# A change to a kernel

A Trainium2 kernel in Tile. Each change is traced through the code before it is run; then its result is given, and at the end why.

## The inputs

From the reference program:

~~~python
kernel_name = 'mk_conv_attn_hybrid_d4_conv_nchw128_9806b4'
~~~

The reference program's inputs, by name, type and shape:

~~~text
x: float32 [4, 128, 64, 64]
L0_conv_w_value: float32 [128, 128]
L0_conv_b_value: float32 [128]
L0_conv_w_off: float32 [128, 256]
L0_conv_b_off: float32 [256]
L0_conv_w_out: float32 [128, 128]
L0_conv_b_out: float32 [128]
L0_conv_bn_gamma: float32 [128]
L0_conv_bn_beta: float32 [128]
L0_conv_bn_mean: float32 [128]
L0_conv_bn_var: float32 [128]
L1_conv_lin1_w: float32 [128, 128]
L1_conv_lin1_b: float32 [128]
L1_conv_dw_w: float32 [128, 1, 3, 3]
L1_conv_dw_b: float32 [128]
L1_conv_fc_in_w: float32 [128, 32]
L1_conv_mam_in_w: float32 [2, 32, 257]
L1_conv_mam_conv_w: float32 [2, 192, 4]
L1_conv_mam_conv_b: float32 [2, 192]
L1_conv_mam_dt_bias: float32 [2, 1]
L1_conv_mam_A_log: float32 [2, 1]
L1_conv_mam_D: float32 [2, 1]
L1_conv_mam_norm_w: float32 [2, 64]
L1_conv_mam_out_w: float32 [2, 64, 32]
L1_conv_fc_out_w: float32 [32, 128]
L1_conv_bn_g: float32 [128]
L1_conv_bn_b: float32 [128]
L1_conv_conv4_w: float32 [128, 128]
L1_conv_conv4_b: float32 [128]
L2_attn_theta_attn: float32 [8]
L2_attn_phi_ffn: float32 [8]
L2_attn_w1: float32 [2048, 8]
L2_attn_b1: float32 [2048]
L2_attn_w2: float32 [128, 2048]
L2_attn_b2: float32 [128]
L2_attn_gamma1: float32 [128]
L2_attn_beta1: float32 [128]
L2_attn_gamma2: float32 [128]
L2_attn_beta2: float32 [128]
L2_ffn_router_w: float32 [128, 8]
L2_ffn_router_b: float32 [8]
L2_ffn_expert_w: float32 [8, 128, 128]
L2_ffn_expert_b: float32 [8, 128]
L3_attn_W1: float32 [256, 16]
L3_attn_b1: float32 [16]
L3_attn_w2: float32 [16, 1]
L3_attn_b2: float32 [1]
L3_ffn_router_w: float32 [128, 8]
L3_ffn_router_b: float32 [8]
L3_ffn_expert_w: float32 [8, 128, 128]
L3_ffn_expert_b: float32 [8, 128]
~~~

## The kernel

This version passes the check below. Parts that the changes do not touch are left out, as marked.

~~~python
from contextlib import ExitStack
import concourse.bass as bass
import concourse.tile as tile
from concourse import mybir
from concourse.masks import make_identity
from concourse._compat import with_exitstack
F32 = mybir.dt.float32
I32 = mybir.dt.int32
F32R = mybir.dt.float32r
AF = mybir.ActivationFunctionType
ALU = mybir.AluOpType
AX = mybir.AxisListType
PSUM = bass.MemoryType.PSUM
DRAM = bass.MemoryType.DRAM
P = 128
NB = 4
# ... lines 17 to 22 left out
G, KP, CG = 8, 9, 16
GK = G * KP
NE = 8
# ... lines 26 to 46 left out
    at, out = 0, {}
# ... lines 48 to 65 left out
class Kernel:
# ... lines 67 to 91 left out
    def layer0(self):
# ... lines 93 to 97 left out
        TG = 4
        NQS = NR // TG
        NO = 27
        M = TG * G
        TW = HW + 2 * E
        NWO = P + NO * G
        with ExitStack() as outer:
            fp = outer.enter_context(tc.tile_pool(name="d0x", bufs=1))
            over = fp.tile([1, 1], I32, name="over")
            with ExitStack() as ctx:
# ... lines 108 to 111 left out
                qp = ctx.enter_context(tc.tile_pool(name="d0q", bufs=2))
# ... lines 113 to 151 left out
                above = cp.tile([P, P], F32, name="above")
# ... lines 153 to 180 left out
                slot = cp.tile([P, NB * NR], F32, name="slot")
# ... lines 182 to 197 left out
                oms = [dram.tile([P, NO * M], F32, name=f"oms{i}") for i in range(NB * NQS)]
# ... lines 199 to 233 left out
                    bn = cp.tile([P, NWO], F32R, name="bn", bufs=2)
                    nc.vector.scalar_tensor_tensor(bn, bs[:, 0], self.ident[:, 1:2], bs[:, 1], ALU.mult, ALU.add)
                    wn = cp.tile([P, NWO], F32, name="wn", bufs=2)
                    nc.vector.tensor_scalar(wn, w, rstd, None, ALU.mult)
                    maps[n] = (wn, bn)
                for _ in statistics(0, nc):
                    pass
                nc = InOrder(tc)
                def stream(n, q):
                    xs = X[:, n * L:(n + 1) * L].rearrange("p (h t x) -> p t h x", h=2, t=NR)
                    return xs[:, TG * q:TG * (q + 1)]
                def tile_order(z):
                    return z.rearrange("p (t h x) -> p t h x", t=TG, h=2)
                def columns(n, q):
                    return slice(n * NR + TG * q, n * NR + TG * (q + 1))
                def tents(om, m, r):
                    D = 2 * r + 1
                    o = om[:, 0:18 * m]
                    tent = wp.tile([P, D, 18 * m], F32, name=f"tent{r}", tag="tent")
                    ab = wp.tile([P, 18 * m], F32, name=f"ab{r}", tag="t0")
                    for d in range(-r, r + 1):
                        if abs(d) == r:
                            k = R2 + r - 1
                            nc.scalar.activation(tent[:, d + r, :], o, AF.Relu, bias=shift[:, k:k + 1],
                                                 scale=float(d // r))
                        else:
                            nc.scalar.activation(ab, o, AF.Abs, bias=shift[:, d + R2:d + R2 + 1])
                            nc.scalar.activation(tent[:, d + r, :], ab, AF.Relu, bias=self.ones[:, 0:1],
                                                 scale=-1.0)
                    return tent
                def near(i):
                    mask = read[i][:, 18 * M:27 * M].rearrange("p (j t g) -> p j t g", j=KP, t=TG)
                    masks = wp.tile([P, KP, TG, G], F32, name="masks")
                    for k in range(TG):
                        nc.scalar.activation(masks[:, :, k, :], mask[:, :, k, :], AF.Copy,
                                             scale=fine[:, i * TG + k:i * TG + k + 1])
                    return masks.rearrange("p j t g -> p (j t g)")
                def weights(mask, tent, wt, m, r):
                    D = 2 * r + 1
                    N = 2 * r + 3
                    ty = tent[:, :, 9 * m:]
                    nc.vector.tensor_tensor(ty, ty, mask.unsqueeze(1).to_broadcast([P, D, 9 * m]), ALU.mult)
                    C = 3 * m
                    Q = wp.tile([P, D, N, C], F32, name=f"Q{r}", tag="Q")
                    def product(out, kx, d0, d1):
                        sh = [P, D, d1 - d0, C]
                        nc.vector.tensor_tensor(
                            out, tent[:, :, 9 * m + kx * C:9 * m + (kx + 1) * C].unsqueeze(2).to_broadcast(sh),
                            tent[:, d0:d1, kx * C:(kx + 1) * C].unsqueeze(1).to_broadcast(sh), ALU.mult)
                    def add(out, a, b):
                        nc.vector.tensor_tensor(out, a, b, ALU.add)
                    product(Q[:, :, 0:D, :], 0, 0, D)
                    product(Q[:, :, D:N, :], 2, D - 2, D)
                    yield
                    t0 = wp.tile([P, D, D, C], F32, name=f"t0{r}", tag="t0")
                    product(t0, 1, 0, D)
                    add(Q[:, :, 1:D + 1, :], Q[:, :, 1:D + 1, :], t0)
                    t1 = wp.tile([P, D, D - 2, C], F32, name=f"t1{r}", tag="t0")
                    product(t1, 2, 0, D - 2)
                    add(Q[:, :, 2:D, :], Q[:, :, 2:D, :], t1)
                    yield
                    wv = wt.rearrange("p s u m -> p u s m")
                    def at(d0, d1, ky):
                        return Q[:, d0:d1, :, ky * m:(ky + 1) * m]
                    nc.scalar.copy(wv[:, 0], at(0, 1, 0)[:, 0])
                    nc.scalar.copy(wv[:, D + 1], at(D - 1, D, 2)[:, 0])
                    add(wv[:, 1:D], at(1, D, 0), at(0, D - 1, 1))
                    add(wv[:, D], at(D - 1, D, 1)[:, 0], at(D - 2, D - 1, 2)[:, 0])
                    add(wv[:, 2:D], wv[:, 2:D], at(0, D - 2, 2))
                    yield
                def which(a):
                    return a // NQS, (a - 1) % NQS
                ordered, mapped, staged, marks, rare = {}, {}, {}, {}, {}
                def order(a):
                    n, q = which(a)
                    xr = qp.tile([P, TG, P], F32, name="xr")
                    nc.scalar.copy(xr.rearrange("p t (h x) -> p t h x", h=2), stream(n, q))
                    ordered[a] = xr
                def project(a, k):
                    n, q = which(a)
                    wn, bn = maps[n]
                    if k == 0:
                        staged[a] = (qp.tile([P, TG, P], F32, name="vb"),
                                     qp.tile([P, NO + 1, TG, G], F32, name="omw"))
                    vb, om = staged[a]
                    ps = pp.tile([P, 512], F32, name="psp", tag="pp")
                    nc.tensor.matmul(ps[:, 0:NWO], ordered[a][:, k, :], wn, start=True, stop=False)
                    nc.tensor.matmul(ps[:, 0:NWO], onesr, bn, start=False, stop=True)
                    mapped[a, k] = ps
                def evict(a, k):
                    n, q = which(a)
                    vb, om = staged[a]
                    ps = mapped.pop((a, k))
                    nc.scalar.copy(om[:, 0:NO, k, :], ps[:, P:NWO].rearrange("p (j g) -> p j g", g=G))
                    nc.scalar.copy(vb[:, k, :], ps[:, 0:P])
                    if k == TG - 1:
                        nc.scalar.copy(om[:, NO], place[:, TG * q:TG * q + TG].unsqueeze(2)
                                       .to_broadcast([P, TG, G]))
                        for h in range(2):
                            y = E + NR * h + TG * q
                            plain.sync.dma_start(tabs[n][E:E + HW, y:y + TG, :], vb[64 * h:64 * h + 64])
                        plain.sync.dma_start(oms[n * NQS + q], om[:, 0:NO].rearrange("p j t g -> p (j t g)"))
                def flags(a):
                    n, q = which(a)
                    om, ts = staged[a][1], columns(n, q)
                    nc.vector.tensor_reduce(wide[:, ts], om[:, 0:18].rearrange("p j t g -> p t j g"),
                                            AX.XY, ALU.max, apply_absolute_value=True)
                    fl = sm.tile([P, TG], F32, name="fl")
                    nc.vector.tensor_scalar(fl, wide[:, ts], float(R), None, ALU.is_gt)
                    nc.scalar.activation(fine[:, ts], fl, AF.Identity, bias=self.ones[:, 0:1], scale=-1.0)
                    k = a % NQS
                    nc.vector.tensor_tensor_scan(cum[:, n, k, 1:TG + 1], self.ones[:, 0:TG], fl,
                                                 cum[:, n, k, 0:1], ALU.mult, ALU.add)
                    nc.vector.tensor_copy(cum[:, n, k + 1, 0:1], cum[:, n, k, TG:TG + 1])
                    marks[a] = fl
                def rank(a):
                    n, q = which(a)
                    fl, k = marks[a], a % NQS
                    ps = pr_.tile([P, 512], F32, name="psr")
                    nc.tensor.matmul(ps[:, 0:1], tri, cum[:, n, k + 1, 0:1], start=True, stop=False)
                    nc.tensor.matmul(ps[:, 0:1], above, cum[:, n, k, 0:1], start=False, stop=True)
                    rk = sm.tile([P, 1], F32, name="rk")
                    nc.scalar.copy(rk, ps[:, 0:1])
                    nc.vector.scalar_tensor_tensor(slot[:, columns(n, q)], cum[:, n, k, 1:TG + 1], rk, fl,
                                                   ALU.add, ALU.mult)
                def onehot(n, q, name, bufs=1):
                    oh = wp.tile([P, TG, P], F32, name=name, bufs=bufs)
                    for k in range(TG):
                        t = n * NR + TG * q + k
                        nc.scalar.activation(oh[:, k, :], count, AF.Abs, bias=slot[:, t:t + 1], scale=-1.0)
                    nc.scalar.activation(oh, oh, AF.Relu, bias=self.ones[:, 0:1], scale=-1.0)
                    return oh
                def collect(a, oh):
                    n, q = which(a)
                    om = staged[a][1]
                    if a % NQS == 0:
                        rare[n] = pc.tile([P, 512], F32, name="rare")
                    for k in range(TG):
                        nc.tensor.matmul(rare[n][:, 0:(NO + 1) * G], oh[:, k, :], om[:, :, k, :],
                                         start=(a % NQS == 0 and k == 0),
                                         stop=(a % NQS == NQS - 1 and k == TG - 1))
                mended = {}
                def exceptions(n):
                    oc = wp.tile([P, NO + 1, G], F32, name="oc")
                    ocf = oc.rearrange("p j g -> p (j g)")
                    nc.scalar.copy(ocf, rare[n][:, 0:(NO + 1) * G])
                    idx = wp.tile([P, W2], I32, name="idx")
                    nc.vector.tensor_scalar(idx, reach, oc[:, NO, 0:1], None, ALU.add)
                    t = tabs[n]
                    runs = bass.AP(t.tensor, t.offset, [[P, TW * TW], [1, P]])
                    wt = wp.tile([P, W2, W2, G], F32, name="wt2")
                    def gather(s):
                        px = qp.tile([P, W2, P], F32, name="px", bufs=2)
                        nc.gpsimd.indirect_dma_start(
                            out=px.rearrange("p u c -> p (u c)"), out_offset=None, in_=runs,
                            in_offset=bass.IndirectOffsetOnAxis(ap=idx[:, s:s + 1], axis=0))
                        return px
                    near_by = [gather(0), gather(1)]
                    yield
                    tent2 = tents(ocf, G, R2)
                    yield
                    yield from weights(ocf[:, 18 * G:27 * G], tent2, wt, G, R2)
                    ps = None
                    for s in range(W2):
                        px = near_by.pop(0)
                        nc.vector.tensor_tensor(
                            px.rearrange("p u (g c) -> p (u g) c", c=CG),
# ... lines 401 to 428 left out
                        plain.sync.dma_start(v[64 * h:64 * h + 64], tabs[n][x:x + HW, y:y + TG + W - 1, :])
                    moved[s] = v
                products, wts, read = {}, {}, {}
                def fetch(i):
                    om = qp.tile([P, NO * M], F32, name="omr")
                    plain.sync.dma_start(om, oms[i])
                    read[i] = om
                def multiply(i, s):
                    pr = qp.tile([P, W, TG * P], F32, name="pr")
                    v = moved[s]
                    v = bass.AP(v.tensor, v.offset, [list(v.ap[0]), [P, W], [CG, M], [1, CG]])
                    nc.vector.tensor_tensor(
                        pr.rearrange("p u (m c) -> p u m c", c=CG), v,
                        wts[i][:, s].unsqueeze(3).to_broadcast([P, W, M, CG]), ALU.mult)
                    products[s] = pr
                    if i + 1 < NB * NQS:
                        move(i + 1, s)
                sums, turned = {}, {}
                def accumulate(i, s):
                    if s == 0:
                        sums[i] = pa.tile([P, TG * P], F32, name="acc")
                    for u in range(W):
                        for k in range(TG):
                            ks = slice(k * P, (k + 1) * P)
                            nc.tensor.matmul(sums[i][:, ks], products[s][:, u, ks], self.ident, is_transpose=True,
                                             start=(s == 0 and u == 0 and k == 0),
                                             stop=(s == W - 1 and u == W - 1), skip_group_check=True)
                def turn(i):
                    aT = qp.tile([P, TG * P], F32, name="aT", bufs=5)
                    nc.scalar.copy(aT, sums[i])
                    turned[i] = aT
                def spread(i, oh):
                    ps = pt.tile([P, TG * P], F32, name="poh", tag="pt")
                    for k in range(TG):
                        nc.tensor.transpose(ps[:, k * P:(k + 1) * P], oh[:, k, :], self.ident)
                    oT = wp.tile([P, TG * P], F32, name="oT", bufs=1)
                    nc.scalar.copy(oT, ps)
                    return oT
                def finish(i, oT):
                    pO = pt.tile([P, TG * P], F32, name="pO", tag="pt")
                    nc.tensor.matmul(pO, w_out, turned[i], start=True, stop=False)
                    nc.tensor.matmul(pO, mended[i // NQS], oT, start=False, stop=True)
                    sl = wp.tile([P, TG * P], F32, name="sl")
                    nc.scalar.activation(sl, pO, AF.Silu, bias=bbi, scale=bsc)
                    return sl
                def settle(i, sl):
                    xs = stream(*divmod(i, NQS))
                    nc.gpsimd.tensor_tensor(xs, xs, tile_order(sl), ALU.add)
                LAST_R = NB * NQS
                ends = {}
                for n in range(NB):
                    for k, qs in ((5, (0, 1)), (6, (2, 3)), (7, (4, 5)), (8, (6, 7))):
                        ends.setdefault(n * NQS + k, []).extend(n * NQS + q for q in qs)
                extra, stat, tent, wgen, mask = None, None, None, None, None
                order(0)
                before = []
                for r in range(-4, LAST_R + 1):
                    if r < 0:
                        ahead = [2 * (r + 4), 2 * (r + 4) + 1]
                    else:
                        ahead = [r + NQS] if r + NQS < NB * NQS else []
                    nxt = ahead[-1] + 1 if ahead else None
                    if r >= 0 and r % NQS == 1 and r < LAST_R:
                        extra = exceptions(r // NQS)
                    if r == -3:
                        stat = statistics(1, nc)
                    if r >= 0 and r % NQS == 3 and r // NQS + 2 < NB:
                        stat = statistics(r // NQS + 2, nc)
                    live = 0 <= r < LAST_R
                    coming = 0 <= r + 1 < LAST_R
                    if coming and r == -1:
                        for s in range(W):
                            move(0, s)
                    if 0 <= r + 2 < LAST_R:
                        fetch(r + 2)
                    if r == -2:
                        tent, mask = tents(read[0], M, R), near(0)
                    if coming:
                        wts[r + 1] = qp.tile([P, W, W, M], F32, name="wt")
                        wgen = weights(mask, tent, wts[r + 1], M, R)
# ... lines 509 to 521 stand in the diff
                            if k + 1 < W:
                                multiply(r, k + 1)
                        if coming and k < 3:
                            next(wgen)
                        for a in ahead:
                            if k and r >= 0:
                                evict(a, k - 1)
                            if k < TG:
                                if k == 0 and a not in ordered:
                                    order(a)
                                project(a, k)
                                if r < 0:
# ... lines 534 to 539 stand in the diff
                                    rank(a)
                                ohs = [onehot(*divmod(i, NQS), "ohs", 2) for i in fins]
                                left = list(zip(fins, ohs))
                                held = None
                            if k == 2:
                                ohc = [onehot(*which(a), "ohc") for a in before]
                            if k == W - 1:
                                for a, oh in zip(before, ohc):
                                    collect(a, oh)
                        if r > 0:
                            if held is not None:
                                settle(held[0], finish(*held))
                                held = None
                            if k > 0 and left:
                                i, oh = left.pop(0)
                                held = i, spread(i, oh)
                        if k == TG - 1 and nxt is not None and nxt < NB * NQS:
                            order(nxt)
                        if k == W - 1:
                            if 0 <= r + 2 < LAST_R and r >= -1:
                                tent, mask = tents(read[r + 2], M, R), near(r + 2)
                            if coming:
                                multiply(r + 1, 0)
                            for a in ahead:
                                flags(a)
                        if extra is not None:
                            next(extra, None)
                    before = ahead
                nc = plain
                m = cp.tile([P, 2], F32, name="m")
                nc.vector.tensor_reduce(m[:, 0:1], wide, AX.X, ALU.max)
                ps = pr_.tile([P, 512], F32, name="psr")
                nc.tensor.matmul(ps[:, 0:NB], self.ones, cum[:, :, NQS, 0], start=True, stop=True)
                nc.vector.tensor_reduce(m[:, 1:2], ps[:, 0:NB], AX.X, ALU.max)
                nc.vector.tensor_scalar(m[:, 0:1], m[:, 0:1], float(R2), None, ALU.is_le)
                nc.vector.tensor_scalar(m[:, 1:2], m[:, 1:2], float(P), None, ALU.is_le)
                nc.vector.tensor_mul(m[:, 0:1], m[:, 0:1], m[:, 1:2])
                pm = pp.tile([P, 512], F32, name="pm", tag="pp")
                nc.tensor.transpose(pm[0:1, 0:P], m[:, 0:1], self.ident)
                mm = cp.tile([1, 1], F32, name="mm")
                nc.vector.tensor_reduce(mm, pm[0:1, 0:P], AX.X, ALU.min)
                nc.vector.tensor_scalar(over, mm, -1.0, 1.0, ALU.mult, ALU.add)
            flag = nc.values_load(over, skip_runtime_bounds_check_because="0 or 1, and only compared")
            with tc.If(flag > 0):
                self.layer0_gather()
    def layer0_gather(self):
        tc, nc, X = self.tc, self.nc, self.X
        for n in range(NB):
            for h in range(2):
                s = slice(n * L + h * L // 2, n * L + (h + 1) * L // 2)
                nc.sync.dma_start(X[:, s], self.ins["x"][n][:, h * L // 2:(h + 1) * L // 2])
        with ExitStack() as ctx:
            cp = ctx.enter_context(tc.tile_pool(name="l0c", bufs=1))
            sm = ctx.enter_context(tc.tile_pool(name="l0s", bufs=2))
            qp = ctx.enter_context(tc.tile_pool(name="l0q", bufs=3))
            gp = ctx.enter_context(tc.tile_pool(name="l0g", bufs=3))
            ip = ctx.enter_context(tc.tile_pool(name="l0i", bufs=1))
            dram = ctx.enter_context(tc.tile_pool(name="l0d", bufs=1, space=DRAM))
            pt = ctx.enter_context(tc.tile_pool(name="l0pt", bufs=3, space=PSUM))
            po = ctx.enter_context(tc.tile_pool(name="l0po", bufs=2, space=PSUM))
            pd = ctx.enter_context(tc.tile_pool(name="l0pd", bufs=1, space=PSUM))
            w_value = self.load(cp, "w_value", [P, P])
            w_off = self.load(cp, "w_off", [P, G * 32])
            w_out = self.load(cp, "w_out", [P, P])
            w_off27 = w_off.rearrange("p (g j) -> p g j", j=32)[:, :, 0:27]
            b_off = self.row("b_off")
            gm = cp.tile([P, P], F32, name="gm")
            gmv = gm.rearrange("p (g c) -> p g c", c=4)
            nc.gpsimd.memset(gm, 0.25)
            nc.gpsimd.affine_select(out=gmv, in_=gmv, compare_op=ALU.is_ge, fill=0.0, base=0,
                                    pattern=[[-4, 32], [0, 4]], channel_multiplier=1)
            nc.gpsimd.affine_select(out=gmv, in_=gmv, compare_op=ALU.is_ge, fill=0.0, base=3,
                                    pattern=[[4, 32], [0, 4]], channel_multiplier=-1)
            bsc = cp.tile([P, 1], F32, name="bsc")
            bbi = cp.tile([P, 1], F32, name="bbi")
            nc.scalar.activation(bsc, self.col("bn0_v"), AF.Sqrt, bias=self.eps5)
            nc.vector.reciprocal(bsc, bsc)
            nc.vector.tensor_mul(bsc, bsc, self.col("bn0_g"))
            nc.vector.tensor_sub(bbi, self.col("b_out"), self.col("bn0_m"))
            nc.vector.tensor_mul(bbi, bbi, bsc)
# ... lines 620 to 630 left out
            by = cp.tile([P, NT, KP], F32, name="by")
# ... lines 632 to 648 left out
            for n in range(NB):
# ... lines 650 to 677 left out
                for b in range(NQ // P):
# ... lines 679 to 684 left out
                    quad = qp.tile([P, G, 4, CG], F32, name="quad")
# ... lines 686 to 692 left out
                for q in range(NT // TQ):
# ... lines 694 to 741 left out
                    for h in range(TQ // 4):
                        pT = pd.tile([P, 512], F32, name="pT", tag="pT")
                        for v in range(4):
# ... lines 745 to 754 left out
                            acc = qp.tile([P, G, CG], F32, name="acc")
# ... lines 756 to 759 left out
                        aT = qp.tile([P, 512], F32, name="aT", bufs=2)
# ... lines 761 to 763 left out
                        sl = qp.tile([P, 512], F32, name="sl", bufs=2)
# ... lines 765 to 768 left out
    def layer1(self, after):
# ... lines 770 to 776 left out
        with ExitStack() as ctx:
# ... lines 778 to 897 left out
            def project(g, j):
                if j == 0:
                    groups[g] = Group()
                    groups[g].tm = gp.tile([P, GS, 384], F32, name="tm", bufs=4)
                    groups[g].u = sp.tile(sh, F32, name="u", bufs=4)
                q = groups[g]
                ps = mm("pstm")
                psv = ps.rearrange("p (d e) -> p d e", d=2)
                for dr in range(2):
                    nc.tensor.matmul(psv[:, dr, 0:193], s4(g, dr, j), wx[:, dr, 64:257], start=True, stop=True)
                q.pt = psv
# ... lines 909 to 1049 left out
            def within(g, j):
                q = groups[g]
                lm = weighted.pop((g, j))
# ... lines 1053 to 1112 left out
            for G in range(-AHEAD, N + 1):
# ... lines 1114 to 1126 left out
                for j in range(GS):
# ... lines 1128 to 1152 left out
                    if first:
                        project(G + 3, j)
# ... lines 1155 to 1243 left out
    def layer2(self):
# ... lines 1245 to 1248 left out
        with ExitStack() as ctx:
# ... lines 1250 to 1326 left out
            def mapped(name, g, dst, t):
                mean, rstd = st.pop((name, g))
# ... lines 1329 to 1349 left out
            def a_less(g):
                k, c = st.pop(("k", g)), st.pop(("c", g))
# ... lines 1352 to 1354 left out
            def a_products(g):
                a, u = st.pop(("a", g)), st["u", g]
# ... lines 1357 to 1360 left out
            def b_norm(g):
                x1 = st["x1", g] = ap.tile([P, GT, P], F32, name="x1", bufs=4)
                mapped("B", g, x1, st.pop(("u", g)))
# ... lines 1364 to 1372 left out
            def b_spread(g):
                q = st.pop(("q", g))
# ... lines 1375 to 1386 left out
            def turned(g, h):
                st["qT", g, h] = sm.tile([P, 512], F32R, name="qT")
                S.copy(st["qT", g, h], st.pop(("pqt", g, h)))
            def fed(g, h):
                st["ff", g, h] = hp.tile([P, 512], F32, name="ff", bufs=2)
                S.activation(st["ff", g, h], st.pop(("pff", g, h)), AF.Identity, bias=self.col("ffn_b2"))
            def turn_back(g, h):
                ff = st.pop(("ff", g, h))
# ... lines 1395 to 1397 left out
            def d_add(g, h):
                x1 = st["x1", g][:, 4 * h:4 * h + 4, :]
                V.tensor_add(x1, x1, st.pop(("ptt", g, h)))
# ... lines 1401 to 1411 left out
            def d_sum(g):
                u, t = st.pop(("u2", g)), stream(g)
                st.pop(("x1", g)), st.pop(("D", g))
# ... lines 1415 to 1436 left out
            def summed(g, h, m):
                if m == 0:
                    st["pff", g, h] = pf.tile([P, 512], F32, name="pff")
                hids = st.pop(("hid", g, h, m))
# ... lines 1441 to 1534 left out
    def moe(self, layer):
# ... lines 1536 to 1539 left out
        with ExitStack() as ctx:
# ... lines 1541 to 1559 left out
            rank = cp.tile([P, NE], F32, name="rank")
            nc.gpsimd.iota(ri, pattern=[[-1, NE]], base=NE, channel_multiplier=0)
            nc.vector.tensor_copy(rank, ri)
# ... lines 1563 to 1588 left out
            def logits(i):
                n, t0 = SIZES[i], first[i]
                nmr, rstd = st.pop(("norm", i))
# ... lines 1592 to 1615 left out
            def gates(i):
                n = SIZES[i]
                vT, lT = st.pop(("logits", i))
# ... lines 1619 to 1643 left out
                for k in range(2):
# ... lines 1645 to 1647 left out
                    nc.vector.tensor_tensor(one, one, rank.unsqueeze(1).to_broadcast(sh), ALU.mult)
# ... lines 1649 to 1795 left out
    def attention(self):
# ... lines 1797 to 1800 left out
        with ExitStack() as outer:
# ... lines 1802 to 1807 left out
            with ExitStack() as ctx:
# ... lines 1809 to 1891 left out
                    t = bp.tile([P, 512], F32, name=f"{to}{k}" + (f"_{q}" if to == "G" else ""),
                                bufs=1 if to == "G" else 3)
# ... lines 1894 to 1899 left out
                    nc.vector.tensor_reduce(top[:, 8 * n + q, (to == "G") * 2 + k:(to == "G") * 2 + k + 1], t,
                                            AX.X, ALU.max)
# ... lines 1902 to 1909 left out
                def products(block, side, again, before, summed):
                    den = num = None
                    now, new = spaces.pop(0), rp.tile([P, 4, 512], F32, name="r", bufs=RB)
# ... lines 1913 to 1918 left out
                    if before is not None:
                        n0, ib0, parts0, end0, cs0, side0, r0 = before
# ... lines 1921 to 2080 left out
                def step(block, parts=()):
# ... lines 2082 to 2085 left out
                    new_held, new_sum, new = products(block, side, again, waiting.pop(), sums.pop())
# ... lines 2087 to 2096 left out
                for n in range(NB):
                    for ib in range(8):
                        todo = list(blocks(ib))
                        for r, parts in enumerate(todo):
                            step((n, ib, parts, r == len(todo) - 1), plan.pop(k, ()))
# ... lines 2102 to 2219 left out
def _lay_out(np, i):
# ... lines 2221 to 2246 left out
    order = np.r_[128:192, 0:128]
    w4 = np.zeros((4, 32, 2, 257), np.float32)
    t4 = np.zeros((4, 32, 2, 192), np.float32)
    for d in range(2):
        for m in range(4):
            w4[m, :, d, 0:192] = w[d][:, 64:256][:, order]
            t4[m, :, d, :] = taps[d][order, 3 - m if d == 0 else m]
# ... lines 2254 to 2286 left out
~~~

## The check

Each version is built for the chip and then run in the instruction-level simulator with its race detector on. The run must end, and the outputs must be finite and agree with the reference within bounds. A version can fail by a data race, a semaphore race, a deadlock, NaN or inf, wrong values, a read of memory that it has not written, or a refusal by the build. The simulator fills memory that was never written with NaN and refuses most reads of bytes that still belong to an earlier tile. Tile gives a tile its slot at its first write; tiles of one tag take their slots in the order in which the code first writes them, while other ready work may be reordered; a deadlock over slots is found when the kernel is built. The race detector takes semaphore waits and drains, with what follows from them, as order. Queue order serves between TensorE's matmuls and transposes, except in the row-tile case below; on another engine it does not order a compute instruction's write after an earlier compute instruction's read, whatever the distance. It also counts as data races, when nothing orders them, two engines on one PSUM bank and 32-partition quadrant, reads included; two matmuls from different row tiles of one tiling mode into one bank and quadrant; and two Pool instructions in which different Q7 cores both read or both write the same 16 partitions, the cores being counted from each operand's start partition. A wait on an engine's compute instruction covers its earlier compute instructions. Most reads of SBUF or PSUM bytes last written under another tensor's name are refused, padding included.

## Change 1, to the kernel above

~~~diff
--- before.py
+++ after.py
@@ -509,13 +509,7 @@
                     fins = ends.get(r, [])
                     if 1 <= r <= LAST_R:
                         turn(r - 1)
-                    def gathering():
-                        for a in before:
-                            rank(a)
-                        for a in before:
-                            collect(a, onehot(*which(a), "ohc"))
-                    if r <= 0:
-                        gathering()
+                    early = {}
                     for k in range(W):
                         if live:
                             accumulate(r, k)
@@ -534,6 +528,13 @@
                                     evict(a, k)
                         if stat is not None:
                             next(stat, None)
+                        if r <= 0 and before:
+                            for a in before if k == 0 else ():
+                                rank(a)
+                            if k in (2, 4):
+                                collect(before[k // 2 - 1], early.pop(k - 1))
+                            if k in (1, 3):
+                                early[k] = onehot(*which(before[k // 2]), "ohc")
                         if r > 0:
                             if k == 0:
                                 for a in before:
~~~

### Trace

1. The diff in order.
 - Hunk 1 removes `gathering()`, which for `r <= 0` ran `rank(a)` for every `a` in `before`, then `onehot` and `collect` for each, all ahead of the `for k in range(W)` loop. It adds a Python dict, `early = {}`.
 - Hunk 2 adds a block inside the k loop for `r <= 0 and before`. `rank` runs at k=0, `onehot` at k=1 and 3, `collect` at k=2 and 4. It stands after the `for a in ahead` block and after `next(stat, None)`. It touches tag "ohc" (wp, bufs=1), "psr", "rk", `slot`, the PSUM tile `rare`, and the reads of `staged[a][1]`, which is tag "omw" in `qp`.

2. Constants. `y = E + NR * h + TG * q` and the `h=2` views split the image into two halves. `L` over 2 halves, `NR` rows each and 64 columns gives NR = 32. With TG = 4, NQS = 8, matching `ends` with queries 0 to 7 per image. `weights` builds N = 2r+3 taps. The tile `wt` is `[P, W, W, M]`, and `wv[:, D + 1]` is the last index, so W = D+2. Near offsets with R = 1 give W = 5, which also agrees with `evict(a, k - 1)` having to reach k = TG = 4. The k values 0 to 4 therefore cover the new block's branches.

3. Python indices. Is any key or element missing? For r=-3, `before = [0, 1]`. k=1 stores `early[1] = onehot(before[0])`. k=2 does `collect(before[0], early.pop(1))`. k=3 stores `early[3]` from `before[1]`. k=4 collects `before[1]` with `early.pop(3)`. For r=-4, `before` is empty and the block is skipped. For r=-2, -1 and 0, `before` is [2,3], [4,5] and [6,7], always two entries. At r=1 the old `r > 0` branch takes over with `[8]`. The indices close.

4. The "ohc" slot. wp gives it bufs=1. The order is onehot(0), collect(0), onehot(1), collect(1), so each new first write follows the readers of the previous tile in the code. At r=1 onehot(8) comes at k=2, after collect(7) at r=0. This closes.

5. `rare` and its accumulation flags. collect(0) allocates `rare[0]` and starts at a=0, k=0. collect(7) stops at r=0, k=4. `exceptions(0)` is created at r=1 and reads `rare[0]` at its first `next`. The collect order 0 to 7 is unchanged, and the reader still comes later. This closes.

6. Rank order. rank(0), rank(1) at k=0 read `marks`, `cum` and write `slot`. `flags` for `ahead` comes only at k=W-1, so no new `fl` or `cum` entry is made before them. The onehots at k=1 and 3 come after their `slot` writes. This closes.

7. The tile `omw`. `qp` is created with bufs=2, and `qp.tile([P, NO + 1, TG, G], F32, name="omw")` carries no override, so the tag has two slots. Who holds them at r=-3? At r=-4, `ahead = [0, 1]`. `project(a, 0)` creates both tiles and `evict(a, k)` writes them first, taking slots 0 and 1. The readers of tile 0 are the DMA to `oms`, `flags(0)`, and `collect(0)` through `om = staged[a][1]`.

8. Round r=-3 by hand, k=0. `ahead = [2, 3]`. `project(2, 0)` creates a third omw tile; since `r < 0`, `evict(2, 0)` follows in this same k. Its line `nc.scalar.copy(om[:, 0:NO, k, :], ...)` is the first write of tile 2, which needs the slot of tile 0. `evict(3, 0)` likewise needs the slot of tile 1. Before the change, collect(0) and collect(1) had already been written above the loop. Now collect(0) stands at k=2 and collect(1) at k=4, both after these first writes. Slot 0 is free only once every accessor of tile 0 is done, collect(0) included.

9. Can collect(0) run first by reordering? collect(0) needs `oh` from onehot(0), ScalarE activations at k=1. Those stand behind evict(2, 0), a ScalarE copy at k=0. The code here sets `nc = InOrder(tc)`, and `nc = plain` only after the loop. Its body is left out, but the separate `plain.sync` for DMAs, and the name, show that compute instructions are kept in code order on their engine. onehot(0) then waits on evict(2, 0), which waits on the release of tile 0, which waits on collect(0), which waits on onehot(0). TensorE has its own obstacle: collect(0) stands behind the later project matmuls, whose "pp" PSUM tiles are freed by evict copies that are themselves blocked. A cycle exists.

10. Could another slot come free? No other omw slot exists: tile 1 is held until collect(1) at k=4, later still. The same happens at r=-2 and -1. At r=0, evict(8, 0) at k=1 needs tile 6's slot, while onehot(6) follows it in that k and collect(6) comes at k=2. In the steady state r > 0, only one tile is produced per round and one is held, so two slots suffice there; that is why the spread-out form works in the old `r > 0` branch.

11. Would the fault instead be a read of another tile's bytes? The release depends on all accessors, so tile 2 is not given tile 0's slot while collect(0) is pending. The scheduler stalls rather than overwrites. No new operand kind appears, and no space is added.

12. Weighing. The slot cycle on "omw" at r=-3, k=0 comes first and depends on no timing, only on code order being held for ScalarE. The one escape is an `InOrder` that permits onehot to pass the evict copy, which its use here speaks against. The expected result is a slot deadlock found at build.

Verdict before the run: it deadlocks (chance of passing: 5 in 100).

### Result

The version deadlocked.

~~~text
DeadlockException: Deadlock detected!
Tile omw_356 (needed by I-360, InstTensorCopy from kernel.py::62) is waiting for a slot of tag 'omw' (without tag= or offset=, a tile's tag is its name) of pool 'd0q' (bufs=2); all of that tag's slots are held by omw_288, omw_297.
If the tiles on a line above must be live at the same time, raise bufs= for their tag or give some of them another tag.
  line 2284, in kernel: with tile.TileContext(nc) as tc:
~~~

## Trying a fix

Steps 7 to 9 found it. omw_288 and omw_297 are the tiles of queries 0 and 1; omw_356 is tile 2, whose first `evict` copy, I-360, precedes collect(0). A repair must carry two more tiles through the warm-up; idle `px` slots can hold them without another tag.

~~~diff
--- before.py
+++ after.py
@@ -315,5 +315,6 @@
                     if k == 0:
                         staged[a] = (qp.tile([P, TG, P], F32, name="vb"),
-                                     qp.tile([P, NO + 1, TG, G], F32, name="omw"))
+                                     qp.tile([P, NO + 1, TG, G], F32, name="omw",
+                                             tag="px" if a < NQS and a % 4 > 1 else "omw"))
                     vb, om = staged[a]
                     ps = pp.tile([P, 512], F32, name="psp", tag="pp")
~~~

Queries 2, 3, 6 and 7 take `px`, the others `omw`. Each pair is collected one round before its tag is wanted again, and collect(7) at r=0 precedes the first `gather` at r=1. An omw tile has 896 floats, as has `px` if W2 is 7, which is likely, so space should not grow. The risks are a left-out use of `px` and a further slot wait hidden by the first, in `statistics` for instance. Chance of passing: 87 in 100.

The patched version passed the check.

The run confirms that alternating the warm-up pairs between `omw` and `px` removes the slot cycle; the patched version was not run on a chip. The patch cures the fault for the check and keeps the spread-out block, but the first `gather` now waits for slots of queries 6 and 7. "must carry two more tiles" is too strong: collecting queries 0 and 1 before `evict(2, 0)`, as the kernel before the change did, also frees the slots, though it gives up the spread-out order. That W2 is 7, and that no left-out line uses `px` during the warm-up, were guesses at lines that are not printed.

## Why change 1 failed

The rule is that a tile waits for a slot of its tag until one is freed, and a slot is freed only after every accessor of its tile, its last reader included. If that reader cannot run before the waiting write, through a dependence or because the order of an engine is held, and no other slot of the tag can come free, the wait closes on itself. Standing later in the code is not enough alone, since other ready work may be reordered. In the kernel before the change, `gathering()` ran all of `before` ahead of the k loop, which released both slots first.

On a chip. The build stops while the instructions are being ordered, so no program exists and nothing reaches a chip.

The trace in hindsight. The forecast was right. Step 8 decided it, with the two-slot count of step 7 and the ScalarE cycle of step 9. Step 9 rested on the left-out body of `InOrder`; the deadlock is consistent with its reading that compute keeps code order. Step 10's later case at r=0, where `evict(8, 0)` at k=1 precedes `collect(6)` at k=2, was never reached. In the patched version queries 6 and 7 lie in `px`, so `evict(8, 0)` finds an `omw` slot released at r=-1. Queries from 8 on use the two `omw` slots alone there, and the build went through, as step 10 expected for r > 0.

To carry over. When the last reader of a tile is moved later in an in-order software pipeline, count for each round the tiles still unread when the next tile of that tag is first written, and compare with `bufs`. Do the prologue rounds separately, since here they produce two tiles per round rather than one.
